# Modulated transformer block: rotary linear attention and a capacity-limited expert layer

A Trainium2 kernel in raw Bass, and a series of changes to it. Each change is traced through the code, then its result is given.

The kernel handles 4096 tokens as NT = 32 tiles of 128. All engines walk the same software pipeline of steps (`ATT`): a first pass normalises, projects, rotates and accumulates the attention state, and a second pass LAG = 18 steps later reads that state, projects, normalises again and forms router logits. In the steps the sync engine issues the loads and stores, PE the matmuls and transposes, and the scalar, vector and Pool engines the elementwise work, with one semaphore per product and one per slot for double-buffered loads. Modulation rows go through `mod_store` in DRAM and come back, broadcast to all partitions, into `mod_all` in steps 15 to 18. After the steps the vector engine does most of the routing, and an expert loop gathers rows, runs split-precision matmuls and adds the weighted results to the output.

## The inputs

The reference program's inputs, by name, type and shape:

~~~text
L0_attn_x: float32 [2, 2048, 256]
L0_attn_W_qkv: float32 [256, 768]
L0_attn_W_out: float32 [256, 256]
L0_ffn_router_w: float32 [8, 256]
L0_ffn_wg: float32 [8, 256, 1024]
L0_ffn_wu: float32 [8, 256, 1024]
L0_ffn_wd: float32 [8, 1024, 256]
L0_c: float32 [2, 256]
L0_wmod: float32 [256, 1536]
~~~

## The kernel

This version passes the check below. Parts that the changes do not touch are left out, as marked.

~~~python
from contextlib import ExitStack
import concourse.bass as bass
from concourse import mybir
P = 128
F32, F32R = mybir.dt.float32, mybir.dt.float32r
BF16, I32 = mybir.dt.bfloat16, mybir.dt.int32
ALU = mybir.AluOpType
ACT = mybir.ActivationFunctionType
AX = mybir.AxisListType.X
B, T, D = 2, 2048, 256
H, HD = 16, 16
HALF = HD // 2
N = B * T
NT = N // P
TB = NT // B
KC = D // P
HC = H // KC
E, TOPK, F = 8, 2, 1024
CAP = int(1.25 * N / E)
CT = CAP // P
XG = -(-CT // 2)
FC = F // P
HCAP = CAP // 2
WEIGHT_LOADS = 2 * KC + 1
WU = 5 * P + P
LAG = TB + 2
LN_EPS, DEN_EPS, TOPW_EPS, GATE_MIN = 1e-5, 1e-6, 1e-6, 0.25
TOP_BIT = 29
SEARCH = 6
NV = 5
XF = 4
FAR = 1 << 20
class Step:
    def __init__(self, k, j, rep):
        self.k, self.j, self.rep = k, j, rep
    def t(self, off):
        return self.k * 2 + (self.j + off)
    def par(self, off):
        return (self.j + off) % 2
    def half(self, off):
        return self.k + (self.j + off) // 2
def wait(eng, sem, value):
    if isinstance(value, int) and value <= 0:
        return
    assert isinstance(value, int) or bass.sinput_min_value(value) > 0
    eng.wait_ge(sem, value)
def wait_apart(eng, sem, value, apart):
    wait(eng, sem, value)
    eng.sem_inc(apart, 1)
def steps(eng, emit, segments):
    for lo, hi, looped in segments:
        if looped:
            with eng.Fori(lo // 2, hi // 2) as k:
                emit(Step(k, 0, lo))
                emit(Step(k, 1, lo + 1))
        else:
            for s in range(lo, hi):
                emit(Step(s // 2, s % 2, s))
ATT = [(-3, 4, False), (4, TB - 2, True), (TB - 2, TB + 8, False), (TB + 8, NT - 4, True),
       (NT - 4, NT + 6, False), (NT + 6, NT + TB, True), (NT + TB, NT + TB + 7, False)]
def alone(s):
    return s.rep >= NT + 6
def stages(s):
    r = s.rep
    u = r - LAG
    on = lambda t: 0 <= t < NT
    return dict(xload=on(r + 4), stats=on(r + 3), norm=on(r + 2), trh=on(r + 1), qkv=on(r), feat=on(r - 1), kv=on(r - 2),
                qload=on(u + 1), xrload=on(u), att=on(u), proj=on(u - 1), scale2=on(u - 2), second=on(u - 3),
                trh2=on(u - 4), logit=on(u - 5))
def build_program(nc, x, w_qkv, w_out, router, wg, wu, wd, c, wmod, rope, consts, out):
# ... lines 71 to 73 left out
    h2_rows = nc.dram_tensor("h2_rows", (N, D), F32, kind="Internal").ap()
    h2_t = h2_rows.rearrange("(n p) d -> n p d", p=P)
    q_store = nc.dram_tensor("q_store", (NT, P, D), F32, kind="Internal").ap()
    mod_store = nc.dram_tensor("mod_store", (B, 4, D), F32, kind="Internal").ap()
    with ExitStack() as ctx:
        def sb(name, shape, dt=F32):
            return ctx.enter_context(nc.sbuf_tensor(name, shape, dt))
        def sem(name):
            return ctx.enter_context(nc.semaphore(name))
        bank = [ctx.enter_context(nc.psum_tensor(f"bank{i}", [P, 512], F32)) for i in range(8)]
# ... lines 84 to 92 left out
        zeros = sb("zeros", [1, 512], BF16)
        rope_sb = sb("rope_sb", [P, TB, 3 * HALF])
        router_sb = sb("router_sb", [E, D])
        routerT = sb("routerT", [P, KC, E])
# ... lines 97 to 147 left out
        def sa(name, shape, dt=F32):
            return own.enter_context(nc.sbuf_tensor(name, shape, dt))
# ... lines 150 to 170 left out
        st2, mv2 = sa("st2", [P, 6]), sa("mv2", [P, 2])
        nm2, ve2 = ([sa(f"{n}_{i}", [P, 1]) for i in range(2)] for n in ("nm2", "ve2"))
        rs2, sh2 = sa("rs2", [P, 1]), sa("sh2", [P, 1])
        xn2, xm2 = [sa(f"xn2_{i}", [P, D]) for i in range(2)], sa("xm2", [P, D])
        h2 = [sa(f"h2_{i}", [P, D]) for i in range(2)]
        h2T = sa("h2T", [P, D])
        own.close()
        big = [sb(f"big{i}", [P, NT, E]) for i in range(8)]
        xg = sb("xg", [P, CT, D])
        xT_h = [sb(f"xT_h{i}", [P, KC, CAP], F32R) for i in range(2)]
        xT_l = [sb(f"xT_l{i}", [P, KC, CAP], F32R) for i in range(2)]
        act_g = [sb(f"act_g{i}", [P, HCAP]) for i in range(2)]
        hid = [sb(f"hid{i}", [P, HCAP]) for i in range(2)]
        hid_h = [sb(f"hid_h{i}", [P, CAP], F32R) for i in range(2)]
        hid_l = [sb(f"hid_l{i}", [P, CAP], F32R) for i in range(2)]
        gw0 = sb("gw0", [P, D])
        gw = sb("gw", [P, CT, D])
        xo, yo = sb("xo", [P, CT, D]), sb("yo", [P, CT, D])
        qk_ps = bank[0][:, :]
        v_ps = bank[1][:, 0:D]
        h2T_ps = bank[6][:, 0:D]
        o_ps = bank[2][:, 0:KC * (P + HC)].rearrange("p (c n) -> p c n", c=KC)
        lg_ps = [bank[6][:, D:D + E], bank[4][:, 0:E]]
        kv_ps = bank[3][:, 0:KC * (P + 1)].rearrange("p (c n) -> p c n", c=KC)
        hT_ps = bank[4][:, 0:D].rearrange("p (c n) -> p c n", c=KC)
        qT_ps = bank[5][:, 0:D]
        oT_ps = [bank[7][:, 0:D], bank[5][:, 0:D]]
        y_ps = bank[7][:, D:2 * D]
        row_ps = (bank[2][0:B, :], bank[7][0:B, :])
        ld_c, ld_mod, ld_const, ld_w = sem("ld_c"), sem("ld_mod"), sem("ld_const"), sem("ld_w")
        ld_rest, st_mod, ld_ga, ld_all = sem("ld_rest"), sem("st_mod"), sem("ld_ga"), sem("ld_all")
        ld_x, ld_q, ld_xr = ([sem(f"{n}{i}") for i in range(2)] for n in ("ld_x", "ld_q", "ld_xr"))
        st_q, st_x2, st_h2 = ([sem(f"{n}{i}") for i in range(2)] for n in ("st_q", "st_x2", "st_h2"))
        pe_pre, act_pre, dve_pre, pool_pre = sem("pe_pre"), sem("act_pre"), sem("dve_pre"), sem("pool_pre")
        link_s, plink_s = sem("link_s"), sem("plink_s")
        bn1, ag1, stat1, pow1, scale1, norm1 = (sem(n) for n in ("bn1", "ag1", "stat1", "pow1", "scale1", "norm1"))
        tr_h, hT_d, qk_done, qkv_done, neg_d = (sem(n) for n in ("tr_h", "hT_d", "qk_done", "qkv_done", "neg_d"))
        rope_m, rope_d, v_done, exp_d, feat_d = (sem(n) for n in ("rope_m", "rope_d", "v_done", "exp_d", "feat_d"))
        tr_q, qT_d, kv_d, kvb_d, kvb_link = (sem(n) for n in ("tr_q", "qT_d", "kv_d", "kvb_d", "kvb_link"))
        o_d, dmax, drec, att_d = sem("o_d"), sem("dmax"), sem("drec"), sem("att_d")
        tr_o, oT_d, y_d, x2_d = sem("tr_o"), sem("oT_d"), sem("y_d"), sem("x2_d")
        bn2, ag2, stat2, pow2, scale2 = (sem(n) for n in ("bn2", "ag2", "stat2", "pow2", "scale2"))
        norm2, pm2, h2_d = sem("norm2"), sem("pm2"), sem("h2_d")
        tr_h2, h2T_d, lg_d, lgc = sem("tr_h2"), sem("h2T_d"), sem("lg_d"), sem("lgc")
        iota_d = sem("iota_d")
        r_dve, r_act, r_pe, r_pool = sem("r_dve"), sem("r_act"), sem("r_pe"), sem("r_pool")
        cnt_d, tot_d, thr_d, base_d, won_d, cand_d = (sem(n) for n in ("cnt_d", "tot_d", "thr_d", "base_d", "won_d", "cand_d"))
        slots_d = sem("slots_d")
        ge_d, in_d, tn_d, ri_d = sem("ge_d"), sem("in_d"), sem("tn_d"), sem("ri_d")
        facts_d, look_d, got_d, fin_l, idx_d = (sem(n) for n in ("facts_d", "look_d", "got_d", "fin_l", "idx_d"))
        raw_a, raw_b, sp_h, sp_l = sem("raw_a"), sem("raw_b"), sem("sp_h"), sem("sp_l")
        ga_d = [sem(f"ga_d{g}") for g in range(XG)]
        trx_d, xh_d, xl_d = sem("trx_d"), sem("xh_d"), sem("xl_d")
        gu_d, silu_d, hid_d, hh_d, hl_d, dn_d = (sem(n) for n in ("gu_d", "silu_d", "hid_d", "hh_d", "hl_d", "dn_d"))
        y_tile, wb_l, wb_d = sem("y_tile"), sem("wb_l"), sem("wb_d")
        gw0_d, gw_d, xo_d, ym_d, yo_d, sc_d = (sem(n) for n in ("gw0_d", "gw_d", "xo_d", "ym_d", "yo_d", "sc_d"))
        apart = sem("apart")
        block = ctx.enter_context(nc.Block())
        @block.sync
        def _(sp):
            sp.dma_start(c_sb[:, :], c).then_inc(ld_c, 16)
# ... lines 232 to 237 left out
            sp.dma_start(rope_sb[:, :, :], rope.rearrange("(n p) d -> p n d", p=P)).then_inc(ld_const, 16)
            def load_weights(e, lo, done, parts=range(WEIGHT_LOADS)):
                hi = lo + FC // 2
                for part in parts:
                    if part < 2 * KC:
                        w, at, k = (wg, wu)[part // KC], (0, 2 * P)[part // KC], part % KC
                        src = w[e, k * P:(k + 1) * P, :].rearrange("p (f n) -> p f n", n=P)[:, lo:hi, :]
                        dst = w_raw[:, lo:hi, at + k * P:at + (k + 1) * P]
                    else:
                        src = wd[e].rearrange("(f p) n -> p f n", p=P)[:, lo:hi, :]
                        dst = w_raw[:, lo:hi, 4 * P:]
                    sp.dma_start(dst, src).then_inc(done, 16)
            def step(s):
# ... lines 251 to 259 left out
                    sp.dma_start(x_re[s.par(o)][:, :], xt[s.t(o)]).then_inc(ld_xr[s.par(o)], 16)
                if on["second"]:
                    o = -LAG - 3
                    wait(sp, h2_d, s.t(o + 1))
                    sp.dma_start(h2_t[s.t(o)], h2[s.par(o)][:, :]).then_inc(st_h2[s.par(o)], 16)
                if on["xload"] and s.rep >= -2:
                    wait(sp, norm1, s.t(3))
                    sp.dma_start(x_in[s.par(4)][:, :], xt[s.t(4)]).then_inc(ld_x[s.par(4)], 16)
                if on["kv"]:
                    wait(sp, qT_d, s.t(-1))
                    sp.dma_start(q_store[s.t(-2)], qT[s.par(-2)][:, :]).then_inc(st_q[s.par(-2)], 16)
                if on["proj"]:
                    o = -LAG - 1
                    wait(sp, x2_d, s.t(o + 1))
                    sp.dma_start(out_t[s.t(o)], x2[s.par(o)][:, :]).then_inc(st_x2[s.par(o)], 16)
                if s.rep in (-1, 0):
                    at = (s.rep + 1) * 2 * D + 2 * D
                    sp.dma_start(wmod_sb[:, :, at:at + 2 * D], wm[:, :, at:at + 2 * D]).then_inc(ld_rest, 16)
                if s.rep == 1:
                    sp.dma_start(router_sb[:, :], router).then_inc(ld_rest, 16)
                    sp.dma_start(wout_sb[:, :, :], w_out.rearrange("(c p) n -> p c n", p=P)).then_inc(ld_rest, 16)
                if s.rep == TB - 2:
                    sp.wait_ge(dve_pre, 5)
                    sp.dma_start(mod_store, mod_row[:, :, :]).then_inc(st_mod, 16)
                if 0 <= s.rep - (TB - 1) < 4:
                    row = s.rep - (TB - 1)
                    if row == 0:
                        sp.wait_ge(st_mod, 16)
                    for b in range(B):
                        sp.dma_start(mod_all[:, b, row, :], mod_store[b, row, :].partition_broadcast(P))\
                            .then_inc(ld_all if row else ld_ga, 16)
                if 0 <= s.rep - (LAG + 1) < WEIGHT_LOADS:
                    part = s.rep - (LAG + 1)
                    load_weights(0, 0, raw_a, parts=(part,))
                    load_weights(0, FC // 2, raw_b, parts=(part,))
            steps(sp, step, ATT)
            sp.wait_ge(sp_h, 4)
            sp.wait_ge(sp_l, 4)
            load_weights(1, 0, raw_a)
            def expert(e, last):
                if last >= 1:
                    return
                wait(sp, sp_h, e * FC + FC)
                wait(sp, sp_l, e * FC + FC)
                load_weights(e + 1, FC // 2, raw_b)
                if last == 0:
                    wait(sp, sp_h, e * FC + FC + FC // 2)
                    wait(sp, sp_l, e * FC + FC + FC // 2)
                    load_weights(e + 2, 0, raw_a)
            with sp.Fori(0, (E - 2) // 2) as k:
                expert(k * 2, 0)
                expert(k * 2 + 1, 0)
            expert(E - 2, 0.5)
        @block.gpsimd
        def _(pool):
            pool.dma_start(pad[:, :], rope[0:1, 0:HALF]).then_inc(sc_d, 16)
            nc.gpsimd.memset(half_neg[:, :], -0.5).then_inc(plink_s, 1)
            nc.gpsimd.memset(ones_b[:, :], 1.0).then_inc(plink_s, 1)
            nc.gpsimd.memset(ones_f[:, :], 1.0).then_inc(plink_s, 1)
            nc.gpsimd.memset(zeros[:, :], 0.0).then_inc(plink_s, 1)
            for i in range(2):
# ... lines 321 to 325 left out
                                    pattern=[[1, P]], channel_multiplier=-1).then_inc(plink_s, 1)
            nc.gpsimd.iota(iota_s[:, :], pattern=[[1, P]], base=0, channel_multiplier=0,
                           allow_small_or_imprecise_dtypes=True).then_inc(plink_s, 1)
            nc.gpsimd.iota(rev[:, :], pattern=[[-1, E]], base=E, channel_multiplier=0,
                           allow_small_or_imprecise_dtypes=True).then_inc(plink_s, 1)
            nc.gpsimd.iota(tile_thr[:, :], pattern=[[P, CT + 1]], base=0, channel_multiplier=0,
                           allow_small_or_imprecise_dtypes=True).then_inc(plink_s, 1)
            nc.gpsimd.iota(vals[:, :, :, 0], pattern=[[0, E], [0, NT]], base=0, channel_multiplier=1,
                           allow_small_or_imprecise_dtypes=True).then_inc(plink_s, 1)
            nc.gpsimd.iota(vals[:, :, :, 1], pattern=[[0, E], [1, NT]], base=1, channel_multiplier=0,
                           allow_small_or_imprecise_dtypes=True).then_inc(plink_s, 1)
            def step(s):
                on = stages(s)
                if on["norm"]:
                    wait(pool, stat1, s.t(3))
                    wait(pool, norm1, s.t(2))
                    nc.gpsimd.tensor_tensor(rs1[:, :], ve1[s.par(2)][:, :], half_neg[:, :], ALU.pow).then_inc(pow1, 1)
                    pool.wait_ge(pow1, s.t(3))
                    nc.gpsimd.tensor_tensor(sh1[:, :], nm1[s.par(2)][:, :], rs1[:, :], ALU.mult).then_inc(scale1, 1)
                if on["scale2"]:
                    o = -LAG - 2
                    wait(pool, stat2, s.t(o + 1))
                    wait(pool, norm2, s.t(o))
                    nc.gpsimd.tensor_tensor(rs2[:, :], ve2[s.par(o)][:, :], half_neg[:, :], ALU.pow).then_inc(pow2, 1)
                    pool.wait_ge(pow2, s.t(o + 1))
                    nc.gpsimd.tensor_tensor(sh2[:, :], nm2[s.par(o)][:, :], rs2[:, :], ALU.mult).then_inc(scale2, 1)
                if on["second"]:
                    o = -LAG - 3
                    b = (s.rep + o) // TB
                    if s.rep + o == 0:
                        pool.wait_ge(ld_all, 3 * B * 16)
                    wait(pool, norm2, s.t(o + 1))
                    wait(pool, h2_d, s.t(o))
                    nc.gpsimd.tensor_tensor(xm2[:, :], xn2[s.par(o)][:, :], mod_all[:, b, 2, :], ALU.mult).then_inc(pm2, 1)
                    pool.wait_ge(pm2, s.t(o + 1))
                    wait(pool, st_h2[s.par(o)], s.half(o) * 16)
                    wait(pool, tr_h2, s.t(o - 1))
                    nc.gpsimd.tensor_tensor(h2[s.par(o)][:, :], xm2[:, :], mod_all[:, b, 1, :], ALU.add)\
                        .then_inc(h2_d, 1)
                if on["qkv"]:
                    wait(pool, rope_m, s.t(1))
                    wait(pool, feat_d, s.t(-1))
                    nc.gpsimd.tensor_tensor(rot[s.par(0)][:, :], rot_a[:, :], rot_b[:, :], ALU.add).then_inc(rope_d, 1)
            steps(pool, step, ATT)
            wT = lambda a: a.rearrange("p n e -> p e n")
            pool.wait_ge(r_dve, 1)
            nc.gpsimd.tensor_copy(w_hi[:, :, :], wgt[:, :, :]).then_inc(r_pool, 1)
            pool.wait_ge(r_pool, 1)
            nc.gpsimd.tensor_tensor(w_r1[:, :, :], wgt[:, :, :], w_hi[:, :, :], ALU.subtract).then_inc(r_pool, 1)
            pool.wait_ge(r_pool, 2)
            nc.gpsimd.tensor_copy(w_mid[:, :, :], w_r1[:, :, :]).then_inc(r_pool, 1)
            pool.wait_ge(r_pool, 3)
            nc.gpsimd.tensor_tensor(w_r2[:, :, :], w_r1[:, :, :], w_mid[:, :, :], ALU.subtract).then_inc(r_pool, 1)
            pool.wait_ge(r_pool, 4)
            nc.gpsimd.tensor_copy(vals[:, :, :, 2], wT(w_hi[:, :, :])).then_inc(r_pool, 1)
            nc.gpsimd.tensor_copy(vals[:, :, :, 3], wT(w_mid[:, :, :])).then_inc(r_pool, 1)
            nc.gpsimd.tensor_copy(vals[:, :, :, 4], wT(w_r2[:, :, :])).then_inc(r_pool, 1)
            def split_low(e, f, count):
                raw = raw_a if f < FC // 2 else raw_b
                wait(pool, raw, (e + 1) * WEIGHT_LOADS * 16)
                wait(pool, sp_h, count + 1)
                nc.gpsimd.tensor_tensor(w_l[:, f, :], w_raw[:, f, :], w_h[:, f, :].bitcast(F32), ALU.subtract)\
                    .then_inc(sp_l, 1)
            for f in range(FC - 2):
                split_low(0, f, f)
            def gather(rows, dst, idx, done):
                for a in range(CT):
                    nc.gpsimd.indirect_dma_start(
                        out=dst[:, a, :], out_offset=None, in_=rows,
                        in_offset=bass.IndirectOffsetOnAxis(ap=idx[:, a:a + 1], axis=0))\
                        .then_inc(done[a // 2] if isinstance(done, list) else done, 16)
            for i in range(2):
                pool.wait_ge(st_h2[i], NT // 2 * 16)
                pool.wait_ge(st_x2[i], NT // 2 * 16)
            pool.wait_ge(idx_d, 1)
            gather(h2_rows, xg, g_idx[0], ga_d)
            def expert(e, par, last):
                for f in (0, 1):
                    split_low(e, FC - 2 + f, e * FC + FC - 2 + f)
                if last < 1:
                    wait_apart(pool, idx_d, e + 2, apart)
                    wait_apart(pool, trx_d, e * XG + XG, apart)
                    gather(h2_rows, xg, g_idx[1 - par], ga_d)
                wait_apart(pool, sc_d, e * CT * 16 + 16, apart)
                gather(out_rows, xo, g_idx[par], xo_d)
                if last < 1:
                    for f in range(FC - 2):
                        split_low(e + 1, f, e * FC + FC + f)
                for a in range(CT):
                    wait_apart(pool, yo_d, e * CT + a + 1, apart)
# ... lines 416 to 425 left out
        def _(act):
# ... lines 427 to 430 left out
            def step(s):
                on = stages(s)
                if on["trh"]:
                    b = (s.rep + 1) // TB
                    if s.rep == -1:
                        act.wait_ge(dve_pre, 3)
# ... lines 437 to 459 left out
                if on["qkv"]:
                    wait(act, qkv_done, s.t(1))
                    wait(act, kv_d, s.t(-1))
                    if s.rep < 2:
                        act.wait_ge(plink_s, 7)
                    nc.scalar.copy(vx[s.par(0)][:, :, 0:P], v_ps.rearrange("p (c n) -> p c n", c=KC)).then_inc(v_done, 1)
                if on["kv"]:
                    wait(act, tr_q, s.t(-1))
                    wait(act, st_q[s.par(-2)], s.half(-2) * 16)
                    nc.scalar.copy(qT[s.par(-2)][:, :], qT_ps).then_inc(qT_d, 1)
                if on["logit"]:
                    o = -LAG - 5
                    wait(act, lg_d, s.t(o + 1))
                    nc.scalar.copy(logits[:, s.t(o), :], lg_ps[alone(s)]).then_inc(lgc, 1)
                if on["scale2"]:
                    o = -LAG - 2
                    wait(act, scale2, s.t(o + 1))
                    wait(act, pm2, s.t(o - 1))
                    nc.scalar.activation(xn2[s.par(o)][:, :], x2[s.par(o)][:, :], ACT.Identity, bias=sh2[:, :], scale=rs2[:, :])\
                        .then_inc(norm2, 1)
                if on["trh2"]:
                    o = -LAG - 4
                    wait(act, tr_h2, s.t(o + 1))
                    wait(act, lg_d, s.t(o))
                    nc.scalar.copy(h2T[:, :], h2T_ps).then_inc(h2T_d, 1)
            steps(act, step, ATT)
            act.wait_ge(r_act, 1)
            nc.scalar.activation(big[1][:, :, :], big[0][:, :, :], ACT.Exp).then_inc(act_pre, 1)
            def split_high(e, f, count, implied=False):
                raw = raw_a if f < FC // 2 else raw_b
                wait(act, raw, (e + 1) * WEIGHT_LOADS * 16)
                if not implied:
                    wait(act, dn_d, count - FC + 1)
                nc.scalar.copy(w_h[:, f, :], w_raw[:, f, :]).then_inc(sp_h, 1)
            for f in range(FC - 2):
                split_high(0, f, f)
            def x_high(e, par, g, bk=7):
                n = min(2, CT - 2 * g) * P
                wait(act, trx_d, e * XG + g + 1)
                nc.scalar.copy(xT_h[par][:, :, 2 * g * P:2 * g * P + n],
                               bank[bk][:, 0:2 * n].rearrange("p (c n) -> p c n", c=KC)).then_inc(xh_d, 1)
            for g in range(XG):
                x_high(0, 0, g, bk=g)
            def expert(e, par, last):
                def gate_weight(a):
                    wait(act, wb_d, e + 1)
                    if a:
                        wait(act, gw_d, e * CT + a)
                    nc.scalar.activation(gw0[:, :], mod_all[:, 0, 3, :], ACT.Copy, scale=w_b[par][:, 0, a:a + 1])\
                        .then_inc(gw0_d, 1)
                for f in range(FC):
                    for h in range(2):
                        i = e * 2 * FC + 2 * f + h
                        wait(act, gu_d, i + 1)
                        if f:
                            wait(act, hid_d, i - 1)
                        nc.scalar.activation(act_g[h][:, :], bank[2 * h][:, 0:HCAP], ACT.Silu).then_inc(silu_d, 1)
                        wait(act, hid_d, i + 1)
                        if f >= 2:
                            wait(act, dn_d, e * FC + f - 1)
                        nc.scalar.copy(hid_h[f % 2][:, h * HCAP:(h + 1) * HCAP], hid[h][:, :]).then_inc(hh_d, 1)
# ... lines 521 to 532 left out
            expert(E - 1, 1, 1)
        @block.vector
        def _(dve):
            chain = [0]
            def link(ins):
                chain[0] += 1
                ins.then_inc(link_s, 1)
                dve.wait_ge(link_s, chain[0])
            V = nc.vector
            dve.wait_ge(pe_pre, 1)
            V.tensor_copy(cT[:, :, :], bank[0][:, 0:KC * B].rearrange("p (c b) -> p c b", c=KC)).then_inc(dve_pre, 1)
            dve.wait_ge(pe_pre, 2)
            V.tensor_copy(mod_col[:, 0, :, :], bank[1][:, 0:KC * B].rearrange("p (c b) -> p c b", c=KC))\
                .then_inc(dve_pre, 1)
            V.tensor_scalar(mod_col[:, 1, :, :], bank[1][:, KC * B:2 * KC * B].rearrange("p (c b) -> p c b", c=KC),
                            1.0, None, ALU.add).then_inc(dve_pre, 1)
            def mod_rows():
                dve.wait_ge(pe_pre, 3)
                V.tensor_copy(routerT[:, :, :], bank[6][:, 0:KC * E].rearrange("p (c e) -> p c e", c=KC))
                V.tensor_copy(mod_row[:, 1, :], row_ps[0][:, D:])
                V.tensor_scalar(mod_row[:, 2, :], row_ps[1][:, 0:D], 1.0, None, ALU.add)
                for i, g in enumerate((row_ps[0][:, 0:D], row_ps[1][:, D:])):
                    V.tensor_scalar(gate_sgn[:, i, :], g, 0.0, 2.0, ALU.is_ge, ALU.mult)
                    link(V.tensor_scalar(gate_mag[:, i, :], g, -1.0, None, ALU.mult))
                    link(V.tensor_tensor(gate_mag[:, i, :], g, gate_mag[:, i, :], ALU.max))
                link(V.tensor_scalar(gate_mag[:, :, :], gate_mag[:, :, :], GATE_MIN, None, ALU.max))
                V.scalar_tensor_tensor(mod_row[:, 0:4:3, :], gate_sgn[:, :, :], -1.0, gate_mag[:, :, :],
                                       ALU.add, ALU.mult).then_inc(dve_pre, 1)
                V.tensor_copy(same_e[:, :], same_f)
            def gate_wout(b):
                dve.wait_ge(ld_ga, B * 16)
                V.tensor_tensor(wout_g[b][:, :, :], wout_sb[:, :, :],
                                mod_all[:, b, 0, :].unsqueeze(1).to_broadcast([P, KC, D]), ALU.mult).then_inc(dve_pre, 1)
            def stats(src, st, mv, nm, ve, bn, ag, done, count):
                V.bn_stats(st[:, :], src).then_inc(bn, 1)
                wait_apart(dve, bn, count, apart)
                V.bn_aggr(mv[:, :], st[:, :]).then_inc(ag, 1)
                dve.wait_ge(ag, count)
                V.tensor_scalar(nm[:, :], mv[:, 0:1], -1.0, None, ALU.mult)
                V.tensor_scalar(ve[:, :], mv[:, 1:2], LN_EPS, None, ALU.add).then_inc(done, 1)
            def step(s):
                on = stages(s)
                if s.rep == -1:
                    dve.wait_ge(ld_w, 16)
                    V.tensor_scalar(wqkv_sb[:, :, 0:D], wqkv_sb[:, :, 0:D], float(HD) ** -0.5, None, ALU.mult)\
                        .then_inc(dve_pre, 1)
                if on["stats"]:
                    wait(dve, ld_x[s.par(3)], (s.half(3) + 1) * 16)
                    wait(dve, scale1, s.t(2))
                    stats(x_in[s.par(3)][:, :], st1, mv1, nm1[s.par(3)], ve1[s.par(3)], bn1, ag1, stat1, s.t(4))
                if s.rep in (TB + 1, TB + 2):
                    gate_wout(s.rep - TB - 1)
                if on["qkv"]:
                    if s.rep == 0:
                        dve.wait_ge(ld_const, 16)
                    cs = rope_sb[:, s.t(-(s.rep // TB) * TB), :]
                    wait(dve, qk_done, s.t(1))
                    wait(dve, rope_d, s.t(0))
                    g = 2 * D // HALF
                    V.tensor_tensor(rot_a[:, :].rearrange("p (g d) -> p g d", d=HALF),
                                    qk_ps.rearrange("p (g d) -> p g d", d=HALF),
                                    cs[:, 0:HALF].unsqueeze(1).to_broadcast([P, g, HALF]), ALU.mult)
                    qv = qk_ps.rearrange("p (g a d) -> p g a d", a=2, d=HALF)
                    rv = rot_b[:, :].rearrange("p (g a d) -> p g a d", a=2, d=HALF)
                    V.tensor_tensor(rv[:, :, 0, :], qv[:, :, 1, :],
                                    cs[:, 2 * HALF:].unsqueeze(1).to_broadcast([P, g // 2, HALF]), ALU.mult)
                    V.tensor_tensor(rv[:, :, 1, :], qv[:, :, 0, :],
                                    cs[:, HALF:2 * HALF].unsqueeze(1).to_broadcast([P, g // 2, HALF]), ALU.mult)\
                        .then_inc(rope_m, 1)
                if on["feat"]:
                    wait(dve, exp_d, s.t(0))
                    wait(dve, tr_q, s.t(-1))
                    wait(dve, kv_d, s.t(-1))
                    V.scalar_tensor_tensor(feat[:, :], rot[s.par(-1)][:, :], 0.0, ex[:, :], ALU.max, ALU.add).then_inc(feat_d, 1)
                if on["att"]:
                    o = -LAG
                    wait(dve, o_d, s.t(o + 1))
                    V.tensor_scalar(den_m[:, :, :], o_ps[:, :, P:], DEN_EPS, None, ALU.max).then_inc(dmax, 1)
                    dve.wait_ge(dmax, s.t(o + 1))
                    V.reciprocal(den_r[:, :, :], den_m[:, :, :]).then_inc(drec, 1)
                    dve.wait_ge(drec, s.t(o + 1))
                    wait(dve, tr_o, s.t(o))
# ... lines 615 to 628 left out
                if s.rep == 3:
                    mod_rows()
                if s.rep in (TB + 1, NT + 1):
                    b = s.rep // TB - 1
                    dve.wait_ge(kv_d, s.rep - 1)
                    V.tensor_tensor(kvb[b][:, :, 0:P], kv_ps[:, :, 0:P],
# ... lines 635 to 640 left out
            X = [t[:, :, :] for t in big]
            Y = [t[:, :] for t in small]
            TT, RED = V.tensor_tensor, V.tensor_reduce
            for i in range(TOP_BIT + 2):
                V.memset(bits[:, i, :], 1 << (TOP_BIT - i) if i <= TOP_BIT else 0)
            dve.wait_ge(lgc, NT)
            dve.wait_ge(plink_s, 13)
# ... lines 648 to 725 left out
            def describe_tiles(e):
                sl = slot[:, e, :]
                TT(tile_ge[:, :, :], sl.unsqueeze(2).to_broadcast([P, NT, CT + 1]),
                   tile_thr[:, :].unsqueeze(1).to_broadcast([P, NT, CT + 1]), ALU.is_ge).then_inc(ge_d, 1)
                dve.wait_ge(ge_d, e + 1)
                RED(tile_no[:, :], tile_ge[:, :, 1:], AX, ALU.add).then_inc(tn_d, 1)
                TT(in_tile[:, :, :], tile_ge[:, :, 0:CT], tile_ge[:, :, 1:], ALU.subtract).then_inc(in_d, 1)
                dve.wait_ge(tn_d, e + 1)
                V.scalar_tensor_tensor(row_in[:, :], tile_no[:, :], -float(P), sl, ALU.mult, ALU.add).then_inc(ri_d, 1)
            def describe_facts(e, part):
                sl = slice(part * NT // 2, (part + 1) * NT // 2)
                if part == 0:
                    wait(dve, look_d, e)
                    dve.wait_ge(in_d, e + 1)
                TT(facts[:, sl, :, :], vals[:, e, sl, :].unsqueeze(3).to_broadcast([P, NT // 2, NV, CT]),
                   in_tile[:, sl, :].unsqueeze(2).to_broadcast([P, NT // 2, NV, CT]), ALU.mult)
            def describe_rows(e, part):
                if part == 0:
                    dve.wait_ge(ri_d, e + 1)
                sl = slice(part * P // 4, (part + 1) * P // 4)
                TT(onehot[:, sl, :], iota_b[:, sl, :], row_in[:, :].unsqueeze(1).to_broadcast([P, P // 4, NT]),
                   ALU.is_equal).then_inc(facts_d, 1)
            def describe(e):
                describe_tiles(e)
                for part in range(2):
                    describe_facts(e, part)
                for part in range(4):
                    describe_rows(e, part)
            def chained(sem, base):
                n = [0]
                def lk(ins):
                    n[0] += 1
                    ins.then_inc(sem, 1)
                    dve.wait_ge(sem, base + n[0])
                return lk
# ... lines 761 to 773 left out
            def find_weights(e, par):
                lk = chained(wb_l, e * 3)
                lk(TT(w_slot[:, 0, :], got[:, 2, :], got[:, 3, :], ALU.add))
                V.tensor_scalar(w_slot[:, 2, :], got[:, 1, :], float(TB) + 0.5, None, ALU.is_ge)
                lk(TT(w_slot[:, 1, :], w_slot[:, 0, :], got[:, 4, :], ALU.add))
                lk(TT(w_b[par][:, 1, :], w_slot[:, 2, :], w_slot[:, 1, :], ALU.mult))
                TT(w_b[par][:, 0, :], w_slot[:, 1, :], w_b[par][:, 1, :], ALU.subtract).then_inc(wb_d, 1)
# ... lines 781 to 785 left out
            def x_low(e, par, g, bk=7):
                n = min(2, CT - 2 * g) * P
                wait(dve, xh_d, e * XG + g + 1)
                sl = slice(2 * g * P, 2 * g * P + n)
                V.tensor_tensor(xT_l[par][:, :, sl], bank[bk][:, 0:2 * n].rearrange("p (c n) -> p c n", c=KC),
                                xT_h[par][:, :, sl].bitcast(F32), ALU.subtract).then_inc(xl_d, 1)
            for g in range(XG):
                x_low(0, 0, g, bk=g)
            def weigh(e):
                wait(dve, sc_d, e * CT * 16 + 16)
                for a in range(CT):
                    if a == CT - 1:
                        wait(dve, dn_d, (e + 1) * FC)
                    elif a % 2 == 0:
                        wait(dve, y_tile, e * (CT // 2) + a // 2 + 1)
                    V.tensor_tensor(yo[:, a, :], bank[4 + a // 2][:, a % 2 * D:(a % 2 + 1) * D], gw[:, a, :], ALU.mult)\
                        .then_inc(ym_d, 1)
            def combine(e, lo, hi):
                wait(dve, xo_d, (e + 1) * CT * 16)
                for a in range(lo, hi):
                    wait(dve, ym_d, e * CT + a + 2)
                    V.tensor_tensor(yo[:, a, :], yo[:, a, :], xo[:, a, :], ALU.add).then_inc(yo_d, 1)
# ... lines 808 to 852 left out
        def _(pe):
            MM = nc.tensor.matmul
            TR = nc.tensor.transpose
# ... lines 856 to 868 left out
            def mod_rows():
                pe.wait_ge(ld_rest, 64)
                for i in range(2):
                    for k in range(KC):
                        at = 2 * D + i * 2 * D
                        MM(row_ps[i], cT[:, k, :], wmod_sb[:, k, at:at + 2 * D], start=k == 0, stop=k == KC - 1)
                for k in range(KC):
                    last = TR(bank[6][:, k * E:(k + 1) * E], router_sb[:, k * P:(k + 1) * P], ident[0:E, 0:E])
                last.then_inc(pe_pre, 1)
            def step(s):
# ... lines 879 to 897 left out
                if on["kv"]:
# ... lines 899 to 903 left out
                    wait(pe, v_done, s.t(-1))
                    if (s.rep - 2) % TB == 0:
                        if s.rep == 2:
                            pe.wait_ge(plink_s, 4)
                        else:
                            pe.wait_ge(kvb_d, 1)
                        MM(bank[3][:, :], zeros[0:1, 0:P], zeros[0:1, :], start=True, stop=False, skip_group_check=True)
# ... lines 911 to 916 left out
                if on["proj"]:
                    o = -LAG - 1
                    wait(pe, att_d, s.t(o + 1))
                    if alone(s):
                        wait(pe, oT_d, s.t(o))
                    else:
                        wait(pe, x2_d, s.t(o))
                    for k in range(KC):
                        last = TR(oT_ps[alone(s)][:, k * P:(k + 1) * P], att[:, k * P:(k + 1) * P], ident[:, :])
                    last.then_inc(tr_o, 1)
                if on["att"]:
                    o = -LAG
                    b = (s.rep + o) // TB
                    if s.rep == LAG:
                        pe.wait_ge(dve_pre, 5)
# ... lines 932 to 947 left out
                if on["proj"]:
                    o = -LAG - 1
                    b = (s.rep + o) // TB
                    wait(pe, oT_d, s.t(o + 1))
                    if s.rep == LAG + 1:
# ... lines 953 to 958 left out
                if on["trh2"]:
# ... lines 960 to 964 left out
                    if on["logit"] and s.rep <= NT + 6:
                        wait(pe, lgc, s.t(o if not alone(s) else o - 1))
                    for k in range(KC):
                        last = TR(h2T_ps[:, k * P:(k + 1) * P], h2[s.par(o)][:, k * P:(k + 1) * P], ident[:, :])
# ... lines 969 to 985 left out
            def look(e):
                wait(pe, facts_d, e * 4 + 4)
                for n in range(NT):
                    last = MM(bank[7][:, 0:NV * CT], onehot[:, :, n], facts[:, n, :, :].rearrange("p v a -> p (v a)"),
                              start=n == 0, stop=n == NT - 1)
                last.then_inc(look_d, 1)
            def transpose_x(e, g, first=False):
                tiles = range(2 * g, min(2 * g + 2, CT))
                wait(pe, ga_d[g], (e + 1) * len(tiles) * 16)
                if not first:
                    wait(pe, xl_d, e * XG + g)
                    wait(pe, got_d, e + 1)
                for k in range(KC):
                    for j, a in enumerate(tiles):
                        at = (k * len(tiles) + j) * P
                        last = TR(bank[g if first else 7][:, at:at + P], xg[:, a, k * P:(k + 1) * P], ident[:, :])
                last.then_inc(trx_d, 1)
            PASSES = ((0, 0), (0, 1), (1, 0))
# ... lines 1004 to 1008 left out
            def expert(e, par, last_e):
                W, XT = (w_h, w_l), (xT_h[par], xT_l[par])
# ... lines 1011 to 1056 left out
def kernel(L0_attn_x, L0_attn_W_qkv, L0_attn_W_out, L0_ffn_router_w, L0_ffn_wg, L0_ffn_wu, L0_ffn_wd, L0_c, L0_wmod):
# ... lines 1058 to 1063 left out
    rope = np.concatenate([np.cos(ang), np.sin(ang), -np.sin(ang)], axis=1).astype(np.float32)
    row = np.arange(P)
    consts = np.concatenate([
        row[:, None] == row[None, :],
        row[:, None] // HD == row[None, :] // HD,
        row[:, None] // HD == np.arange(HC)[None, :],
        row[:, None] == np.arange(E)[None, :],
        row[:, None] % E == row[None, :] % E,
    ], axis=1).astype(np.float32)
    arrays = {
# ... lines 1074 to 1077 left out
    aps = {n: nc.dram_tensor(n, a.shape, mybir.dt.from_np(a.dtype), kind="ExternalInput").ap()
           for n, a in arrays.items()}
    out = nc.dram_tensor("out", (B, T, D), F32, kind="ExternalOutput").ap()
# ... lines 1081 to 1084 left out
~~~

## The check

Each version is built for the chip and then run in the instruction-level simulator with its race detector on. The run must end, and the outputs must be finite and agree with the reference within bounds. A version can fail by a data race (a PSUM bank conflict among them), a semaphore race, a deadlock, NaN or inf, wrong values, a read of memory that it has not written, or a refusal by the build. The simulator fills memory that was never written with NaN and refuses most reads of bytes that still belong to an earlier tile.

## Change 1, to the kernel above

~~~diff
--- before.py
+++ after.py
@@ -198,7 +198,7 @@
         y_ps = bank[7][:, D:2 * D]
         row_ps = (bank[2][0:B, :], bank[7][0:B, :])
         ld_c, ld_mod, ld_const, ld_w = sem("ld_c"), sem("ld_mod"), sem("ld_const"), sem("ld_w")
-        ld_rest, st_mod, ld_ga, ld_all = sem("ld_rest"), sem("st_mod"), sem("ld_ga"), sem("ld_all")
+        ld_rest, st_mod, ld_all = sem("ld_rest"), sem("st_mod"), sem("ld_all")
         ld_x, ld_q, ld_xr = ([sem(f"{n}{i}") for i in range(2)] for n in ("ld_x", "ld_q", "ld_xr"))
         st_q, st_x2, st_h2 = ([sem(f"{n}{i}") for i in range(2)] for n in ("st_q", "st_x2", "st_h2"))
         pe_pre, act_pre, dve_pre, pool_pre = sem("pe_pre"), sem("act_pre"), sem("dve_pre"), sem("pool_pre")
@@ -287,7 +287,7 @@
                         sp.wait_ge(st_mod, 16)
                     for b in range(B):
                         sp.dma_start(mod_all[:, b, row, :], mod_store[b, row, :].partition_broadcast(P))\
-                            .then_inc(ld_all if row else ld_ga, 16)
+                            .then_inc(ld_all, 16)
                 if 0 <= s.rep - (LAG + 1) < WEIGHT_LOADS:
                     part = s.rep - (LAG + 1)
                     load_weights(0, 0, raw_a, parts=(part,))
@@ -353,7 +353,7 @@
                     o = -LAG - 3
                     b = (s.rep + o) // TB
                     if s.rep + o == 0:
-                        pool.wait_ge(ld_all, 3 * B * 16)
+                        pool.wait_ge(ld_all, 4 * B * 16)
                     wait(pool, norm2, s.t(o + 1))
                     wait(pool, h2_d, s.t(o))
                     nc.gpsimd.tensor_tensor(xm2[:, :], xn2[s.par(o)][:, :], mod_all[:, b, 2, :], ALU.mult).then_inc(pm2, 1)
@@ -560,7 +560,7 @@
                                        ALU.add, ALU.mult).then_inc(dve_pre, 1)
                 V.tensor_copy(same_e[:, :], same_f)
             def gate_wout(b):
-                dve.wait_ge(ld_ga, B * 16)
+                dve.wait_ge(ld_all, 2 * B * 16)
                 V.tensor_tensor(wout_g[b][:, :, :], wout_sb[:, :, :],
                                 mod_all[:, b, 0, :].unsqueeze(1).to_broadcast([P, KC, D]), ALU.mult).then_inc(dve_pre, 1)
             def stats(src, st, mv, nm, ve, bn, ag, done, count):
~~~

The change drops the semaphore `ld_ga`, posts all eight `mod_all` loads on `ld_all`, and sets the waits to `2 * B * 16` in `gate_wout` and `4 * B * 16` on Pool. Two things are to be checked: whether `ld_all` at `2 * B * 16` implies that both row 0 loads of `mod_all` have landed, and whether Pool's `4 * B * 16` equals the full count posted on `ld_all`.

SP issues the eight loads in pairs: row 0 in step TB - 1 = 15, row 1 in 16, row 2 in 17, row 3 in 18. Each load adds 16, so the pairs carry `ld_all` to 32, 64, 96 and 128. DVE first meets `dve.wait_ge(ld_all, 2 * B * 16)`, 64, in its step 17.

SP's printed waits ahead of row 2 in step 17 are `norm1` at 20 and `qT_d` at 16, for tiles 19 and 15, whose `stats` and `feat` belong to DVE's step 16. Row 2 can therefore be in flight while DVE waits. The Trainium skill's page "DMA: Bandwidth & Descriptors" states that every engine posts its own +1, so loads sharing a semaphore fill each other's counts. Row 2 can supply part of the 64 while row 1 is unfinished: a semaphore race. Row 0's bytes would survive on a chip, because `stats` in step 17 has already waited for x tile 20, issued behind them on the same 16 engines.

Pool's 128 equals 8 × 16, but the wait in `gate_wout` is already undecided.

Verdict: it fails with a semaphore race.

Result: the version failed with a semaphore race.

~~~text
SemaphoreRace: SP (I-147) increments semaphore 106:ld_all from 64 to 80 and is not ordered after DVE (I-3332)'s wait for it >= 64, which can be met by SP (I-139) (incremented it to 48), SP (I-140) (incremented it to 64) and also by SP (I-140) (incremented it to 64) and this update: on hardware the wait may pass after either.
~~~

## Change 2, to the kernel above

~~~diff
--- before.py
+++ after.py
@@ -560,7 +560,7 @@
                                        ALU.add, ALU.mult).then_inc(dve_pre, 1)
                 V.tensor_copy(same_e[:, :], same_f)
             def gate_wout(b):
-                dve.wait_ge(ld_ga, B * 16)
+                dve.wait_ge(ld_all, 2 * B * 16)
                 V.tensor_tensor(wout_g[b][:, :, :], wout_sb[:, :, :],
                                 mod_all[:, b, 0, :].unsqueeze(1).to_broadcast([P, KC, D]), ALU.mult).then_inc(dve_pre, 1)
             def stats(src, st, mv, nm, ve, bn, ag, done, count):
~~~

The change makes `gate_wout` wait for `2 * B * 16` on `ld_all` in place of `B * 16` on `ld_ga`. Two things are to be checked: whether the sync engine can issue the loads that bring `ld_all` to that count without needing DVE work behind `gate_wout`, and whether that count orders the row 0 loads of `mod_all` before `gate_wout` reads them.

`ld_all` counts rows 1 to 3 only: 32 after SP's step 16, 64 after 17, 96 after 18. `gate_wout(0)` stands in DVE's step 17. SP's printed waits ahead of row 2 in step 17 are `norm1` at 20 and `qT_d` at 16, for tiles 19 and 15, whose `stats` and `feat` are in DVE's step 16. Neither needs work behind `gate_wout(0)`, so 64 is reached.

Row 3 cannot add to the count early. In step 18, ahead of row 3, SP waits for `qT_d` at 17; ACT's copy stands behind `wait(act, kv_d, s.t(-1))`, 17; PE has `pe.wait_ge(kvb_d, 1)` ahead of that tile's kv work; and DVE forms `kvb[0]` in step 17 behind `gate_wout(0)`. So 64 means rows 1 and 2 in full.

Row 0 posts on `ld_ga`, but it was issued in step 15 with the same 128-partition shape, over the same 16 engines. The Trainium skill's page "DMA: Bandwidth & Descriptors" states that an increment lands only after every earlier write of its engine. Row 0 has landed.

Verdict: it passes the check.

Result: the version passed the check.

## Change 3, on top of change 2

~~~diff
--- before.py
+++ after.py
@@ -487,7 +487,7 @@
             nc.scalar.activation(big[1][:, :, :], big[0][:, :, :], ACT.Exp).then_inc(act_pre, 1)
             def split_high(e, f, count, implied=False):
                 raw = raw_a if f < FC // 2 else raw_b
-                wait(act, raw, (e + 1) * WEIGHT_LOADS * 16)
+                wait(act, raw, (e + 1) * 5 * 16)
                 if not implied:
                     wait(act, dn_d, count - FC + 1)
                 nc.scalar.copy(w_h[:, f, :], w_raw[:, f, :]).then_inc(sp_h, 1)
@@ -560,7 +560,7 @@
                                        ALU.add, ALU.mult).then_inc(dve_pre, 1)
                 V.tensor_copy(same_e[:, :], same_f)
             def gate_wout(b):
-                dve.wait_ge(ld_all, 2 * B * 16)
+                dve.wait_ge(ld_all, 16)
                 V.tensor_tensor(wout_g[b][:, :, :], wout_sb[:, :, :],
                                 mod_all[:, b, 0, :].unsqueeze(1).to_broadcast([P, KC, D]), ALU.mult).then_inc(dve_pre, 1)
             def stats(src, st, mv, nm, ve, bn, ag, done, count):
~~~

The change writes 5 for `WEIGHT_LOADS` in the wait of `split_high` and lowers the wait of `gate_wout` on `ld_all` from `2 * B * 16` to 16. Two things are to be checked: whether 5 equals the loads that `load_weights` posts per expert on `raw_a` and `raw_b`, and whether `ld_all` at 16 orders the row 0 loads of `mod_all` before `gate_wout` reads them.

`load_weights` runs over `range(WEIGHT_LOADS)`, and `WEIGHT_LOADS = 2 * KC + 1` with KC = 256 // 128 = 2 is 5: four parts of `wg` and `wu`, one of `wd`, each adding 16 to `done`. The literal gives `split_high` the same number, so the first place holds.

`ld_all` counts rows 1 to 3, and row 0 posts on `ld_ga`. In step 16 SP issues row 1 for both batches in `for b in range(B)` with no wait between them. Each load delivers its 16 as one increment from each of 16 engines that finish independently. `dve.wait_ge(ld_all, 16)` in DVE's step 17 can be met by the first load's sixteen, or by eight engines that have finished both loads while the other eight have posted nothing. The count names no load, so it orders nothing: a semaphore race at `gate_wout`.

On a chip row 0 would be intact, since `stats` in step 17 has already waited on `ld_x` for tile 20, issued after row 0 on the same engines. The wait itself is still undecided, and the check refuses that.

Verdict: it fails with a semaphore race.

Result: the version failed with a semaphore race.

~~~text
SemaphoreRace: DVE (I-3332) waits for semaphore $107 ld_all >= 16, which can be met by SP (I-139) (incremented it to 16) and also by SP (I-140) (incremented it to 32): on hardware the wait may pass after either.
~~~

## Change 4, to the kernel above

~~~diff
--- before.py
+++ after.py
@@ -353,7 +353,7 @@
                     o = -LAG - 3
                     b = (s.rep + o) // TB
                     if s.rep + o == 0:
-                        pool.wait_ge(ld_all, 3 * B * 16)
+                        pool.wait_ge(ld_all, 16)
                     wait(pool, norm2, s.t(o + 1))
                     wait(pool, h2_d, s.t(o))
                     nc.gpsimd.tensor_tensor(xm2[:, :], xn2[s.par(o)][:, :], mod_all[:, b, 2, :], ALU.mult).then_inc(pm2, 1)
~~~

The change lowers Pool's one wait on `ld_all`, ahead of the first `second` stage, from `3 * B * 16` to 16. Two things are to be checked: whether rows 1 and 2 of `mod_all` have landed for both batches whenever Pool reads them, and whether the load of row 3 is still ordered before `gate_weight` reads it on the scalar engine.

Pool meets this wait in step LAG + 3 = 21, where `s.rep + o == 0`. The six loads on `ld_all` leave SP in steps 16, 17 and 18. Earlier in Pool's step 21 the `norm` block waits for `stat1` at `s.t(3)`, 24. DVE posts that in its step 20, after waiting for `ld_x[1]` at 192, the twelfth load there: x tile 23, which SP issues in step 19, behind row 3.

Tile 23 spans 128 partitions and so all 16 engines, the same ones as the `mod_all` loads. The Trainium skill's page "DMA: Bandwidth & Descriptors" states that a semaphore increment lands only after every earlier write from its engine. All six loads have thus landed and `ld_all` is 96 before Pool looks at it. With no increment outstanding, a threshold of 16 is unambiguous, and rows 1 and 2 are in place for both batches.

`gate_weight` reads row 3 after `wait(act, wb_d, e + 1)`. DVE posts `wb_d` in `find_weights`, behind `dve.wait_ge(lgc, NT)` and its own step 20 wait on `ld_x[1]`. Row 3 is ordered too.

Verdict: it passes the check.

Result: the version passed the check.

## Change 5, to the kernel above

~~~diff
--- before.py
+++ after.py
@@ -580,8 +580,8 @@
                     wait(dve, ld_x[s.par(3)], (s.half(3) + 1) * 16)
                     wait(dve, scale1, s.t(2))
                     stats(x_in[s.par(3)][:, :], st1, mv1, nm1[s.par(3)], ve1[s.par(3)], bn1, ag1, stat1, s.t(4))
-                if s.rep in (TB + 1, TB + 2):
-                    gate_wout(s.rep - TB - 1)
+                if s.rep in (TB, TB + 1):
+                    gate_wout(s.rep - TB)
                 if on["qkv"]:
                     if s.rep == 0:
                         dve.wait_ge(ld_const, 16)
~~~

The change runs each of the two `gate_wout` calls one step earlier, at `TB` and `TB + 1`. Two things are to be checked: whether the sync engine can issue both row 0 loads of `mod_all` without needing DVE work behind `gate_wout(0)`, and whether every wait on `dve_pre` still stands for the same finished instructions once the two increments come earlier.

`gate_wout(0)` now stands in DVE's step 16 and waits for `ld_ga` at B * 16 = 32. Only the two row 0 loads post there, from SP's step TB - 1 = 15, so 32 is their full count. SP's last printed waits on the way are `dve_pre` at 5 in step 14, from `mod_rows` in DVE's step 3; `st_mod` at 16, from SP's own store; and in step 15 `norm1` at 18 and `qT_d` at 14, for tiles 17 and 13, whose `stats` and `feat` are in DVE's step 14. None needs DVE's step 16. The other operand, `wout_sb`, is covered by PE's `ld_rest` wait at 64 ahead of `pe_pre` 3, which DVE awaits in step 3.

`dve_pre` receives three increments before the steps, the fourth in step -1 and the fifth from `mod_rows` in step 3. The two `gate_wout` calls remain sixth and seventh, in the same order on one in-order engine. ACT's wait at 3, SP's at 5 and PE's at 5 in step LAG = 18 all concern earlier instructions, so each count keeps its meaning.

Verdict: it passes the check.

Result: the version passed the check.
